# A change to a kernel

A Trainium2 kernel in raw Bass. Each change is traced through the code before it is run; then its result is given, and at the end why.

## The kernel

This version passes the check below. Parts that the changes do not touch are left out, as marked.

~~~python
from contextlib import ExitStack
import concourse.bass as bass
from concourse import mybir
F32 = mybir.dt.float32
F32R = mybir.dt.float32r
I32 = mybir.dt.int32
ALU = mybir.AluOpType
ACT = mybir.ActivationFunctionType
AX_X = mybir.AxisListType.X
P = 128
B, S, D = 8, 1024, 512
HD, MEM = 128, 64
WIDTH = 2048
KT = D // P
HALF = 512
TILES = S // P
HTILES = HALF // P
CH = WIDTH // P
# ... lines 19 to 21 left out
SCALE = HD ** -0.5
EPS = 1e-5
# ... lines 24 to 30 stand in the diff
NJ = len(JOBS)
BANKS = 8
U_KS, U_KL, U_VL, U_VS = 0, 2, 4, 6
T_QL, T_QS, T_MEM, T_PRED = range(4)
def wait_alone(eng, sem, value, passed):
    eng.wait_ge(sem, value)
    eng.sem_inc(passed, 1)
# ... lines 38 to 41 left out
def build(nc, x, w, out):
    xnT_d = nc.dram_tensor("xnT_scratch", [2 * B, P, KT, 2, HALF], F32)
    kv_d = nc.dram_tensor("kv_scratch", [B, P, 8, 2, HALF], F32)
    tile_d = nc.dram_tensor("tile_scratch", [B * TILES, P, 2, 4, P], F32)
    ffn_d = nc.dram_tensor("ffn_scratch", [CH, P, 2, 2, D], F32)
    with ExitStack() as outer:
        def sb(name, shape, dt):
            return outer.enter_context(nc.sbuf_tensor(name, shape, dt))
# ... lines 50 to 70 stand in the diff
        def sem(name):
            return ctx.enter_context(nc.semaphore(name))
        wp_hi = sb("wp_hi", [P, KT, 8 * P], F32R)
        wp_lo = sb("wp_lo", [P, KT, 8 * P], F32R)
        sm = sb("sm", [P, 7, P], F32)
        sm_hi = sb("sm_hi", [P, 7, P], F32R)
        sm_lo = sb("sm_lo", [P, 7, P], F32R)
        bkT = sb("bkT", [P, 2, MEM], F32)
        bkT_s = sb("bkT_s", [P, 2, 2, MEM], F32R)
# ... lines 80 to 87 stand in the diff
        b_mo = sb("b_mo", [P, 1], F32)
        xin = sb("xin1", [P, HTILES, D], F32)
# ... lines 90 to 94 left out
        xn = sb("xn", [P, HTILES, D], F32)
# ... lines 96 to 107 left out
        we = sb("we", [P, HTILES, 2, MEM], F32)
# ... lines 109 to 112 left out
        ffn = sb("ffn", [P, 2, 2, D], F32R)
# ... lines 114 to 118 left out
        rows_in = sem("rows_in")
# ... lines 120 to 123 left out
        kv_l = sem("kv1_l")
        tiles_l = sem("tiles_l")
# ... lines 126 to 132 stand in the diff
        bkT_split = sem("bkT_split")
        bm_ps = sem("bm_ps")
# ... lines 135 to 152 left out
        sp_passed, pe_passed = sem("sp1_passed"), sem("pe_passed")
# ... lines 154 to 169 left out
        with nc.Block() as block:
            @block.sync
            def _(sp):
                sp.dma_start(xin[:, :, :], x[0, 0:HALF, :].rearrange("(t p) d -> p t d", p=P)).then_inc(x_in, 16)
# ... lines 174 to 176 left out
                for k in range(KT):
                    pairs = wp[:, k, 2 * P:8 * P].rearrange("p (i h n) -> p i h n", h=2, n=P)
                    for head, weights in enumerate((w["local_qkv_w"], w["sparse_qkv_w"])):
# ... lines 180 to 184 left out
                sp.dma_start(sm[:, 0:2, :], w["mem_out_w"].rearrange("(k p) n -> p k n", p=P)).then_inc(sm_in, 16)
                sp.dma_start(sm[:, 2:4, :], w["pred1_w"].rearrange("p (k n) -> p k n", k=2)).then_inc(sm_in, 16)
                sp.dma_start(sm[:, 4:6, :], w["pred2_w"].rearrange("(k p) n -> p k n", p=P)).then_inc(sm_in, 16)
                sp.dma_start(sm[0:MEM, 6, :], w["memory_bank"]).then_inc(sm_in, 16)
                sp.dma_start(b_pi[:, :], column("pred_in_b")).then_inc(sm_in, 16)
                sp.dma_start(b_p2[:, :], column("pred2_b")).then_inc(sm_in, 16)
                sp.dma_start(b_mo[:, :], column("mem_out_b")).then_inc(sm_in, 16)
# ... lines 192 to 200 stand in the diff
                sp.dma_start(xin[:, :, :], x[0, HALF:S, :].rearrange("(t p) d -> p t d", p=P)).then_inc(x_in, 16)
                def load_ffn(chunk):
                    raw = ffn[:, :, LOW, :].bitcast(F32)
                    sp.dma_start(raw[:, W1, :].rearrange("p (k n) -> p k n", n=P),
                                 w["w1"].rearrange("(k p) n -> p k n", p=P)[:, :, bass.ds(chunk * P, P)])\
                        .then_inc(ffn_in, 16)
                    sp.dma_start(raw[:, W2, :], w["w2"].rearrange("(c p) n -> p c n", p=P)
                                 [:, bass.ds(chunk, 1), :].rearrange("p c n -> p (c n)")).then_inc(ffn_in, 16)
                load_ffn(0)
                def steps(b):
                    for hh in range(2):
                        n = 2 * b + hh
                        nb = (b + 1) & (B - 1)
                        wait_alone(sp, xn_ready, n + 2, sp_passed)
                        sp.dma_start(xin[:, :, :],
                                     x[bass.ds(nb, 1), hh * HALF:(hh + 1) * HALF, :]
# ... lines 217 to 225 left out
                        wait_alone(sp, kv_l, 4 * n + 2, sp_passed)
                        store_kv(0)
                        wait_alone(sp, ffn_l, n + 1, sp_passed)
                        sp.dma_start(ffn_d[bass.ds(n, 1), :, :, :, :].rearrange("a p i s n -> p (a i s n)"),
                                     ffn[:, :, :, :].bitcast(F32).rearrange("p i s n -> p (i s n)")).then_inc(ffn_st, 16)
                        wait_alone(sp, tiles_l, 4 * n + 4, sp_passed)
                        sp.dma_start(tile_d[bass.ds(n * HTILES, HTILES), :, :, :, :]
# ... lines 233 to 235 left out
                        wait_alone(sp, ffn_st, 16 * n + 16, sp_passed)
                        load_ffn((n + 1) & (CH - 1))
                        wait_alone(sp, kv_l, 4 * n + 4, sp_passed)
                        store_kv(2)
                steps(0)
                with sp.Fori(1, B) as b:
                    steps(b)
                sp.wait_ge(xnT_st, 16 * 2 * B)
                sp.wait_ge(kv_st, 16 * 4 * B)
                sp.wait_ge(tiles_st, 16 * 2 * B)
                sp.wait_ge(ffn_st, 16 * 2 * B)
# ... lines 247 to 266 stand in the diff
                                    (ww_lo[:, k - KT, :], ww[:, k - KT, :], ww_hi[:, k - KT, :]))
                    pool.tensor_tensor(lo_, src, hi.bitcast(F32), ALU.subtract).then_inc(w_split, 1)
                def left(value, hi, ready):
                    pool.tensor_tensor(value, value.bitcast(F32), hi.bitcast(F32), ALU.subtract).then_inc(ready, 1)
                def steps(b):
                    for hh in range(2):
                        n = 2 * b + hh
                        for name, slot in (("ql", T_QL), ("qs", T_QS), ("kl", "kl"), ("ks", "ks"), ("p2", T_PRED),
# ... lines 275 to 278 left out
                            elif name in ("v01", "v23"):
                                c = slice(2 * P * slot, 2 * P * (slot + 1))
# ... lines 281 to 290 left out
            def _(act):
# ... lines 292 to 309 left out
                for k in range(KT):
                    nc.scalar.activation(ww_hi[:, k, :], ww[:, k, :], ACT.Copy).then_inc(w_h, 1)
# ... lines 312 to 383 left out
            def _(dve):
                def subtract(out, value, hi):
                    return nc.vector.tensor_tensor(out, value, hi.bitcast(F32), ALU.subtract)
                def layer_norm(n):
# ... lines 388 to 405 left out
                    for _ in range(NEWTON):
                        link(nc.vector.tensor_tensor(nt[:, :], rstd[:, :], rstd[:, :], ALU.mult))
                        link(nc.vector.tensor_tensor(nt[:, :], nt[:, :], var[:, :], ALU.mult))
                        link(nc.vector.scalar_tensor_tensor(out=rstd[:, :], in0=nt[:, :], scalar=1.5, in1=rstd[:, :],
                                                            op0=ALU.add, op1=ALU.mult))
                    for t in range(HTILES):
                        last = nc.vector.tensor_scalar(xn[:, t, :], xin[:, t, :], mv[:, t, 0:1],
                                                       rstd[:, t:t + 1], ALU.subtract, ALU.mult)
# ... lines 414 to 416 left out
                dve.wait_ge(consts, CONSTS)
                nc.vector.tensor_copy(sm_hi[:, :, :], sm[:, :, :]).then_inc(sm_split, 1)
                dve.wait_ge(sm_split, 1)
                subtract(sm_lo[:, :, :], sm[:, :, :], sm_hi[:, :, :]).then_inc(sm_split, 1)
                for k in range(KT):
                    dve.wait_ge(bank_read, k + 1)
                    subtract(xnT[:, 0, k, LOW, :], xnT32[:, k, :], xnT[:, 0, k, HI, :])\
                        .then_inc(xlo_ready, 1)
                dve.wait_ge(bkT_out, 1)
# ... lines 426 to 439 stand in the diff
                        n = 2 * b + hh
                        for name, slot in (("mp", XP), ("pi", PIN)):
                            dve.wait_ge(bank_read, done(n, name))
                            subtract(act_lo[:, slot, :], act32[:, slot, :], act_hi[:, slot, :]).then_inc(lo_ready, 1)
                        dve.wait_ge(job_done, done(n, "ms"))
                        part = ps[:, bank(hh, "ms"), :].rearrange("p (t i m) -> p t i m", i=2, m=MEM)
                        nc.vector.tensor_copy(mscore[:, :, :], part[:, :, 1, :]).then_inc(ms_step, 1)
                        dve.wait_ge(ms_step, 2 * n + 1)
                        nc.vector.tensor_tensor(mscore[:, :, :], mscore[:, :, :], part[:, :, 0, :], ALU.add)\
# ... lines 449 to 464 left out
                        subtract(act_hi[MEM:P, WT, :], act32[MEM:P, WT % 2, :], act_hi[MEM:P, WT, :]).then_inc(lo_ready, 1)
                        dve.wait_ge(ghi_ready, n + 1)
                        subtract(gelu_lo[:, :, :], gelu[:, :, :], gelu_hi[:, :, :]).then_inc(lo_ready, 1)
                        for k in range(KT):
                            dve.wait_ge(bank_read, done(n, f"tr{k}"))
                            subtract(xnT[:, 1 - hh, k, LOW, :], xnT32[:, k, :], xnT[:, 1 - hh, k, HI, :]).then_inc(xlo_ready, 1)
# ... lines 471 to 475 left out
            def _(pe):
# ... lines 477 to 481 left out
                pe.wait_ge(consts, CONSTS)
# ... lines 483 to 486 left out
                nc.tensor.transpose(ps[:, BANKS - 1, 0:MEM], sm[0:MEM, 6, :], ident[0:MEM, 0:MEM]).then_inc(bkT_ps, 1)
# ... lines 488 to 493 left out
                def steps(b):
                    for hh in range(2):
                        n = 2 * b + hh
                        for name in JOBS:
# ... lines 498 to 539 left out
                            elif name == "mo":
# ... lines 541 to 546 left out
                                last = nc.tensor.matmul(dst, bm_lo[0:MEM, :], act_hi[0:MEM, WT, :], start=False,
                                                        stop=True)
                            elif name in ("v01", "v23"):
                                v = slice(VL * P, (VS + 1) * P)
                                for tt in range(2):
                                    t = 2 * int(name == "v23") + tt
                                    c = slice(t * P, (t + 1) * P)
# ... lines 554 to 560 left out
                                last = transposes(int(name[2]), bk)
                            last.then_inc(job_done, 1)
# ... lines 563 to 569 stand in the diff
    with ExitStack() as ctx:
        def sb(name, shape, dt):
            return ctx.enter_context(nc.sbuf_tensor(name, shape, dt))
        def sem(name):
            return ctx.enter_context(nc.semaphore(name))
# ... lines 575 to 577 left out
        w1 = sb("w1s", [P, W1_RING, 2, D], F32R)
        w2 = sb("w2s", [P, W2_RING, 2, D], F32R)
# ... lines 580 to 596 left out
        pT_s = sb("pT_s", [P, TILES, 2, 2, P], F32R)
        at = sb("at", [P, 2 * P], F32)
        at_hi = sb("at_hi", [P, 2, 2 * P], F32R)
# ... lines 600 to 606 stand in the diff
        acc = ctx.enter_context(nc.psum_tensor("acc", [P, HTILES, D], F32))
        w1_in = [sem(f"w1_in{j}") for j in range(W1_RING)]
# ... lines 609 to 615 stand in the diff
        pT_h, pT_l = sem("pT_h"), sem("pT_l")
        at_h, at_l = sem("at_h"), sem("at_l")
        f1_done = sem("f1_done")
        f2_done = sem("f2_done")
        ffn_done = sem("ffn_done")
# ... lines 621 to 626 left out
        tanh_ready = sem("tanh_ready")
# ... lines 628 to 633 left out
        nml_ready = sem("nml_ready")
        masked = sem("masked")
# ... lines 636 to 647 stand in the diff
        with nc.Block() as block:
            @block.sync
            def _(sp):
                def load_w1(C, c):
                    if not known_first(C, W1_RING):
                        wait_alone(sp, f1_done, C - W1_RING + 1, sp_passed)
                    sp.dma_start(w1[:, c % W1_RING, :, :].bitcast(F32).rearrange("p s n -> p (s n)"),
                                 ffn_d[c % CH, :, W1, :, :].rearrange("p s n -> p (s n)"))\
                        .then_inc(w1_in[c % W1_RING], 16)
                def load_w2(C, c):
                    if not known_first(C, W2_RING):
                        wait_alone(sp, f2_done, C - W2_RING + 1, sp_passed)
                    sp.dma_start(w2[:, c % W2_RING, :, :].bitcast(F32).rearrange("p s n -> p (s n)"),
                                 ffn_d[c % CH, :, W2, :, :].rearrange("p s n -> p (s n)"))\
                        .then_inc(w2_in[c % W2_RING], 16)
                def load_kv(unit, src):
                    sp.dma_start(kv[:, unit:unit + 2, :, :].bitcast(F32).rearrange("p u s n -> p (u s n)"),
                                 kv_d[bass.ds(src, 1), :, unit:unit + 2, :, :]
                                 .rearrange("a p u s n -> p (a u s n)")).then_inc(kv_in[unit], 16)
                def load_xn(h, parity, src):
                    if not known_first(h, 2):
                        wait_alone(sp, f1_done, CH * (h - 1), sp_passed)
                    for k in range(KT):
                        sp.dma_start(xnT[:, parity, k, :, :].bitcast(F32).rearrange("p s n -> p (s n)"),
                                     xnT_d[bass.ds(src, 1), :, k, :, :].rearrange("a p s n -> p (a s n)"))\
                            .then_inc(xnT_in[parity][k], 16)
                def load_tl(m, T, src):
                    if not known_first(m, TL_RING):
                        wait_alone(sp, mix_done, m - TL_RING + 1, sp_passed)
                    sp.dma_start(tl[:, T % TL_RING, :, :, :].bitcast(F32).rearrange("p i s n -> p (i s n)"),
                                 tile_d[bass.ds(src, 1), :, :, :, :].rearrange("a p i s n -> p (a i s n)"))\
                        .then_inc(tl_in[T % TL_RING], 16)
                load_tl(0, 0, 0)
                load_kv(U_KS, 0)
                load_w1(0, 0)
                load_xn(0, 0, 0)
                load_w1(1, 1)
                load_kv(U_KL, 0)
# ... lines 686 to 698 stand in the diff
                                 gate[:, T % HTILES, :]).then_inc(out_st[T % HTILES], 16)
                def slots(b):
                    nb = (b + 1) & (B - 1)
                    for T in range(TILES):
                        m, C = b * TILES + T, b * BC + T * HC
                        c = T * HC
# ... lines 705 to 712 stand in the diff
                            load_kv(U_KS, nb)
                        if T == 0 and not known_first(b, 1):
                            wait_alone(sp, pv_done, m - 1, sp_passed)
                            load_kv(U_VL, b)
# ... lines 717 to 723 left out
                        if T == TILES - 1:
                            wait_alone(sp, sl_done, m + 1, sp_passed)
                            load_kv(U_KL, nb)
# ... lines 727 to 730 left out
                        if T == 0 and not known_first(b, 1):
                            wait_alone(sp, pv_done, m, sp_passed)
                            load_kv(U_VS, b)
                        load_w2(C + 5, c + 5)
                        if T % 2 == 0:
# ... lines 736 to 749 stand in the diff
            def _(act):
                def sparse_scores(m, parity):
                    act.wait_ge(ss_done, m + 1)
                    if not known_first(m, 2):
                        act.wait_ge(masked, m - 1)
                    nc.scalar.activation(sc[:, parity, :], scores[:, :], ACT.Copy, scale=SCALE).then_inc(sc_ready, 1)
                def chunk(C, c):
                    act.wait_ge(f1_done, C + 1)
                    if not known_first(C, 2):
                        act.wait_ge(h_l, C - 1)
                        act.wait_ge(f2_done, C - 1)
                    bias = b1[:, c % CH:c % CH + 1]
                    nc.scalar.activation(h32[:, c % 2, :], hid[:, :], ACT.Relu, bias=bias)
                    nc.scalar.activation(h_hi[:, c % 2, :], hid[:, :], ACT.Relu, bias=bias).then_inc(h_h, 1)
                def transposed(g, t):
                    i = 2 * g + t
                    act.wait_ge(tr_done, i + 1)
                    for j in range(2):
                        if not known_first(i, 1):
                            act.wait_ge(pT_l, 2 * i - 1 + j)
                        c = slice(j * 512, (j + 1) * 512)
# ... lines 771 to 774 left out
                def head_out(g, head):
                    act.wait_ge(pv_done, g + 1)
                    if not known_first(g, 1):
# ... lines 778 to 789 stand in the diff
                def sparse_exponents(m, T):
                    act.wait_ge(nms_ready, m + 1)
                    nc.scalar.activation(prob[:, 1 + T % 2, :], sc[:, T % 2, :], ACT.Exp,
                                         bias=nms[:, T % 2:T % 2 + 1]).then_inc(es_ready, 1)
                def local_probabilities(m):
                    act.wait_ge(nml_ready, m + 1)
                    nc.scalar.activation(prob[:, 0, :], scores[:, :], ACT.Exp, bias=nml[:, :], scale=SCALE,
                                         accum_out=sums[:, 0:1]).then_inc(el_ready, 1)
                    act.wait_ge(invl_ready, m + 1)
                    nc.scalar.activation(prob[:, 0, :], prob[:, 0, :], ACT.Copy, scale=inv[:, 0:1])\
                        .then_inc(pl_ready, 1)
                def slots(b):
                    for T in range(TILES):
                        m, C, c = b * TILES + T, b * BC + T * HC, T * HC
                        h = 2 * b + T // HTILES
                        some = not known_first(m, 1)
                        sparse_scores(m, T % 2)
                        chunk(C, c)
# ... lines 808 to 826 stand in the diff
                        chunk(C + 3, c + 3)
                        if T % 2 == 1:
                            head_out(m - 1, 0)
                slots(0)
                with act.Fori(1, B) as b:
                    slots(b)
                last = B * TILES - 1
# ... lines 834 to 841 stand in the diff
                    return nc.gpsimd.tensor_tensor(out_, value, hi_.bitcast(F32), ALU.subtract).then_inc(ready, 1)
# ... lines 843 to 845 left out
                def transposed(g, t):
                    i = 2 * g + t
                    for j in range(2):
                        pool.wait_ge(pT_h, 2 * i + j + 1)
                        half = slice(j * HTILES, (j + 1) * HTILES)
# ... lines 851 to 855 left out
                def residual(m, T):
                    t = T % HTILES
                    pool.wait_ge(gate_ready, m + 1)
                    pool.wait_ge(mix_ready, m + 1)
# ... lines 860 to 867 stand in the diff
                        m, C, c = b * TILES + T, b * BC + T * HC, T * HC
                        some = not known_first(m, 1)
                        chunk(C, c)
                        if some:
                            transposed(m - 1, 0)
                        chunk(C + 1, c + 1)
                        if T % 2 == 0:
                            if some:
                                transposed(m - 1, 1)
                            chunk(C + 2, c + 2)
                            if some:
                                head_out(m - 1, 1)
                            if not known_first(m, HTILES):
                                residual(m - HTILES, T)
                        else:
                            if not known_first(m, HTILES):
# ... lines 884 to 890 left out
                with pool.Fori(1, B) as b:
                    slots(b)
                last = B * TILES - 1
                transposed(last, 0)
                transposed(last, 1)
                residual(last - 3, TILES - 4)
                head_out(last, 1)
                for T in range(HTILES + 1, TILES):
                    residual((B - 1) * TILES + T, T)
            @block.vector
            def _(dve):
                def apply_threshold(m, T):
                    dve.wait_ge(step, 1 + STEPS * (T + 1))
                    dve.wait_ge(es_ready, m + 1)
                    nc.vector.scalar_tensor_tensor(out=prob[:, 1 + T % 2, :], in0=sc[:, T % 2, :], scalar=kth[:, :],
                                                   in1=prob[:, 1 + T % 2, :], op0=ALU.is_ge, op1=ALU.mult,
# ... lines 907 to 918 stand in the diff
                        dve.wait_ge(prod_ready, m - 1)
                    nc.vector.scalar_tensor_tensor(out=mixed[:, t % 2, :], in0=o[:, :], scalar=0.5, in1=half_bias[:, :],
                                                   op0=ALU.mult, op1=ALU.add).then_inc(mix_ready, 1)
                def full_max(m):
# ... lines 923 to 925 left out
                    nc.vector.tensor_scalar(nml[:, :], mxl[:, :], -SCALE, None, ALU.mult).then_inc(nml_ready, 1)
                def full_inverse(m):
                    dve.wait_ge(el_ready, m + 1)
# ... lines 929 to 935 stand in the diff
                        return done[0]
# ... lines 937 to 940 left out
                    for r in range(ROUNDS):
                        own = slice(8 * r, 8 * r + 8)
                        dve.wait_ge(step, l_step)
                        l_step = count(nc.vector.max(top_l[:, own], larger[:, :]))
                        if r < ROUNDS_S:
# ... lines 946 to 955 stand in the diff
                            full_inverse(m)
# ... lines 957 to 963 left out
                        if r == 0:
                            nc.vector.tensor_scalar(nms[:, T % 2:T % 2 + 1], top_l[:, 0:1], -1.0, None, ALU.mult)\
# ... lines 966 to 969 left out
                                                           ALU.min))
# ... lines 971 to 979 stand in the diff
                        if not known_first(m, 1):
                            apply_threshold(m - 1, (T - 1) % TILES)
                        if T == 0:
                            if not known_first(m, 1):
# ... lines 984 to 987 left out
                slots(0)
# ... lines 989 to 995 stand in the diff
            def _(pe):
                def f1(C, c, h):
                    pe.wait_ge(w1_in[c % W1_RING], (16 // W1_RING) * (C - c % W1_RING) + 16)
                    if not known_first(C, 1):
                        pe.wait_ge(h_h, C)
                    r, parity = c % W1_RING, (c // CH) % 2
                    for k in range(KT):
                        if c % CH == 0:
                            pe.wait_ge(xnT_in[parity][k], 8 * (h - parity) + 16)
                        n = slice(k * P, (k + 1) * P)
                        last = product(nc, hid[:, :], w1[:, r, HI, n], w1[:, r, LOW, n],
                                       xnT[:, parity, k, HI, :], xnT[:, parity, k, LOW, :], k == 0, k == KT - 1)
                    last.then_inc(f1_done, 1)
                def f2(C, c, h):
                    pe.wait_ge(h_l, C + 1)
                    r = c % W2_RING
                    pe.wait_ge(w2_in[r], (16 // W2_RING) * (C - r) + 16)
# ... lines 1013 to 1027 stand in the diff
                                       tl[:, r, LOW, slot, :], kv[:, unit + j, HI, :], kv[:, unit + j, LOW, :],
                                       True, True)
                    last.then_inc(done, 1)
                def transposes(own):
                    for j in range(TILES):
                        last = nc.tensor.transpose(scores[:, j * P:(j + 1) * P], prob[:, own, j * P:(j + 1) * P],
                                                   ident[:, :])
                    last.then_inc(tr_done, 1)
                def head_out(g, unit):
                    for j in range(TILES):
                        if j % HTILES == 0:
                            pe.wait_ge(pT_l, 4 * g + 3 + j // HTILES)
                        u, c = unit + j // HTILES, slice((j % HTILES) * P, (j % HTILES + 1) * P)
                        last = product(nc, o[:, 0:2 * P], kv[:, u, HI, c], kv[:, u, LOW, c], pT_s[:, j, HI, :, :],
                                       pT_s[:, j, LOW, :, :], j == 0, j == TILES - 1)
                    last.then_inc(pv_done, 1)
                def mix(m, r):
                    n = slice((r % 2) * P, (r % 2 + 1) * P)
                    for j in range(2):
                        product(nc, o[:, :], at_hi[:, j, n], at_lo[:, j, n], ww_hi[:, j, :], ww_lo[:, j, :],
                                j == 0, False)
                    for j in (T_MEM, T_PRED):
                        last = product(nc, o[:, :], tl[:, r, HI, j, :], tl[:, r, LOW, j, :], ww_hi[:, j, :],
                                       ww_lo[:, j, :], False, j == T_PRED)
                    last.then_inc(mix_done, 1)
# ... lines 1053 to 1057 left out
                def slots(b):
                    for T in range(TILES):
                        m, C, c = b * TILES + T, b * BC + T * HC, T * HC
                        h, t = 2 * b + T // HTILES, T % HTILES
                        some = not known_first(m, 1)
# ... lines 1063 to 1079 left out
                        f1(C + 1, c + 1, h)
                        if T % 2 == 0:
                            if some:
# ... lines 1083 to 1086 left out
                            f1(C + 2, c + 2, h)
                            if some:
# ... lines 1089 to 1092 left out
                            if some:
                                if not known_first(m, 3):
                                    pe.wait_ge(mix_ready, m - 2)
                                if T == 2:
# ... lines 1097 to 1106 stand in the diff
                            f2(C, c, h)
                            if not known_first(m, 2):
                                pe.wait_ge(mix_ready, m - 2)
                                mix(m - 2, (T - 2) % TL_RING)
                            f1(C + 2, c + 2, h)
# ... lines 1112 to 1114 left out
                            f1(C + 3, c + 3, h)
                            if not known_first(m, 2):
                                pe.wait_ge(mix_ready, m - 1)
                            if T == 1:
                                pe.wait_ge(kv_in[U_VL], 16 * b + 16)
                            head_out(g, U_VL)
                        f2(C + 2, c + 2, h)
                slots(0)
                with pe.Fori(1, B) as b:
# ... lines 1124 to 1163 left out
~~~

## The check

Each version is built for the chip and then run in the instruction-level simulator with its race detector on. The run must end, and the outputs must be finite and agree with the reference within bounds. A version can fail by a data race, a semaphore race, a deadlock, NaN or inf, wrong values, a read of memory that it has not written, or a refusal by the build. The simulator fills memory that was never written with NaN and refuses most reads of bytes that still belong to an earlier tile.

## Change 1, to the kernel above

~~~diff
--- before.py
+++ after.py
@@ -24,7 +24,6 @@
 LOWEST, HIGHEST = -3.0e38, 3.0e38
 RSQRT_SEED = float(0x5F3759DF)
 NEWTON = 3
-LO_ROW = 32
 MP, PI, QL, QS, KL, KS, VL, VS = range(8)
 JOBS = ["mp", "pi", "ql", "ms", "p1a", "p1b", "qs", "wt", "kl", "ks", "p2",
         "tr0", "tr1", "tr2", "tr3", "mo", "v01", "v23"]
@@ -50,21 +49,20 @@
         ident = sb("ident", [P, P], F32)
         ww_hi = sb("ww_hi", [P, KT, D], F32R)
         ww_lo = sb("ww_lo", [P, KT, D], F32R)
-        rows = sb("rows", [P, D], F32R)
-        pick = sb("pick", [P, P], F32R)
+        b2 = sb("b2", [P, D], F32)
         half_bias = sb("half_bias", [P, D], F32)
         b1 = sb("b1", [P, CH], F32)
-        stage1(nc, x, w, xnT_d, kv_d, tile_d, ffn_d, ident, ww_hi, ww_lo, rows, pick, half_bias, b1)
-        stage2(nc, x, xnT_d, kv_d, tile_d, ffn_d, ident, ww_hi, ww_lo, rows, pick, half_bias, b1, out)
+        stage1(nc, x, w, xnT_d, kv_d, tile_d, ffn_d, ident, ww_hi, ww_lo, b2, half_bias, b1)
+        stage2(nc, x, xnT_d, kv_d, tile_d, ffn_d, ident, ww_hi, ww_lo, b2, half_bias, b1, out)
 HI, LOW = 0, 1
 W1, W2 = 0, 1
-def stage1(nc, x, w, xnT_d, kv_d, tile_d, ffn_d, ident, ww_hi, ww_lo, rows, pick, half_bias, b1):
+def stage1(nc, x, w, xnT_d, kv_d, tile_d, ffn_d, ident, ww_hi, ww_lo, b2, half_bias, b1):
     XP, PIN, WT = range(3)
     LO = ["xp", "pin", "wt", "gelu"]
     KV_SLOT = {"ks": 0, "kl": 1}
     PER = 2 * NJ
     SM_LOADS = 9
-    CONSTS = 7
+    CONSTS = 3
     with ExitStack() as ctx:
         def sb(name, shape, dt):
             return ctx.enter_context(nc.sbuf_tensor(name, shape, dt))
@@ -80,8 +78,6 @@
         bm = sb("bm", [P, P], F32)
         bm_hi = sb("bm_hi", [P, P], F32R)
         bm_lo = sb("bm_lo", [P, P], F32R)
-        pick32 = sb("pick32", [P, P], F32)
-        rows32 = sb("rows32", [P, D], F32)
         b_pi = sb("b_pi", [P, 1], F32)
         b_p1 = sb("b_p1", [P, 2], F32)
         b_p2 = sb("b_p2", [P, 1], F32)
@@ -126,7 +122,6 @@
         consts = sem("consts")
         w_h = sem("w_h")
         w_split = sem("w_split")
-        rows_h = sem("rows_h")
         sm_split = sem("sm_split")
         bkT_ps = sem("bkT_ps")
         bkT_out = sem("bkT_out")
@@ -192,9 +187,7 @@
                 with nc.allow_non_contiguous_dma(reason="biases by column"):
                     sp.dma_start(b_p1[:, :], w["pred1_b"].rearrange("(k p) -> p k", p=P)).then_inc(sm_in, 16)
                     sp.dma_start(b1[:, :], w["b1"].rearrange("(k p) -> p k", p=P)).then_inc(sm_in, 16)
-                sp.wait_ge(consts, 1)
-                for row in (0, LO_ROW):
-                    sp.dma_start(rows32[row:row + 1, :], w["b2"].rearrange("(a n) -> a n", a=1)).then_inc(rows_in, 16)
+                sp.dma_start(b2[:, :], w["b2"].partition_broadcast(P)).then_inc(rows_in, 16)
                 sp.dma_start(half_bias[:, :], w["warboss_b"].partition_broadcast(P)).then_inc(rows_in, 16)
                 sp.dma_start(ww[:, :, :], w["warboss_w"].rearrange("(k p) n -> p k n", p=P)).then_inc(ww_in, 16)
                 sp.wait_ge(xn_ready, 1)
@@ -247,20 +240,12 @@
                 sp.wait_ge(ffn_in, 32 * (2 * B + 1))
             @block.gpsimd
             def _(pool):
-                pool.memset(rows32[:, :], 0.0).then_inc(consts, 1)
+                pool.memset(sm[MEM:P, 6, :], 0.0).then_inc(consts, 1)
                 pool.wait_ge(consts, 1)
-                pool.memset(sm[MEM:P, 6, :], 0.0).then_inc(consts, 1)
+                pool.memset(ident[:, :], 0.0).then_inc(consts, 1)
                 pool.wait_ge(consts, 2)
-                pool.memset(ident[:, :], 0.0).then_inc(consts, 1)
-                pool.wait_ge(consts, 3)
-                pool.memset(pick32[:, :], 0.0).then_inc(consts, 1)
-                pool.wait_ge(consts, 4)
                 pool.affine_select(out=ident[:, :], in_=ident[:, :], compare_op=ALU.not_equal, fill=1.0,
                                    base=0, pattern=[[-1, P]], channel_multiplier=1).then_inc(consts, 1)
-                for i, row in enumerate((0, LO_ROW)):
-                    pool.wait_ge(consts, 5 + i)
-                    pool.affine_select(out=pick32[:, :], in_=pick32[:, :], compare_op=ALU.not_equal, fill=1.0,
-                                       base=-row, pattern=[[0, P]], channel_multiplier=1).then_inc(consts, 1)
                 for k in range(2 * KT):
                     pool.wait_ge(w_h, k + 1)
                     lo_, src, hi = ((wp_lo[:, k, :], wp[:, k, :], wp_hi[:, k, :]) if k < KT else
@@ -426,14 +411,8 @@
                 subtract(bkT_s[:, 1, :, :], bkT[:, :, :], bkT_s[:, 0, :, :]).then_inc(bkT_split, 1)
                 dve.wait_ge(bm_out, 1)
                 subtract(bm_lo[:, :], bm[:, :], bm_hi[:, :]).then_inc(bm_split, 1)
-                dve.wait_ge(rows_in, 16 * 3)
-                dve.wait_ge(consts, CONSTS)
-                nc.vector.tensor_copy(pick[:, :], pick32[:, :])
+                dve.wait_ge(rows_in, 16 * 2)
                 nc.vector.tensor_scalar(half_bias[:, :], half_bias[:, :], 0.5, None, ALU.mult)
-                nc.vector.tensor_copy(rows[:, :], rows32[:, :]).then_inc(rows_h, 1)
-                dve.wait_ge(rows_h, 1)
-                lo_rows = slice(LO_ROW, 2 * LO_ROW)
-                subtract(rows[lo_rows, :], rows32[lo_rows, :], rows[lo_rows, :])
                 layer_norm(1)
                 def steps(b):
                     for hh in range(2):
@@ -563,7 +542,7 @@
                 steps(0)
                 with pe.Fori(1, B) as b:
                     steps(b)
-def stage2(nc, x, xnT_d, kv_d, tile_d, ffn_d, ident, ww_hi, ww_lo, rows, pick, half_bias, b1, out):
+def stage2(nc, x, xnT_d, kv_d, tile_d, ffn_d, ident, ww_hi, ww_lo, b2, half_bias, b1, out):
     HC = CH // HTILES
     BC = 2 * CH
     W1_RING, W2_RING, TL_RING = 2, 4, 4
@@ -600,7 +579,8 @@
         at_lo = sb("at_lo", [P, 2, 2 * P], F32R)
         mixed = sb("mixed", [P, 2, D], F32)
         gate = sb("gate", [P, HTILES, D], F32)
-        xin = sb("xin", [P, D], F32)
+        xin = sb("xin", [P, 2, D], F32)
+        th = sb("th", [P, D], F32)
         scores = ctx.enter_context(nc.psum_tensor("scores", [P, S], F32))
         hid = ctx.enter_context(nc.psum_tensor("hid", [P, HALF], F32))
         o = ctx.enter_context(nc.psum_tensor("o", [P, D], F32))
@@ -609,7 +589,7 @@
         w2_in = [sem(f"w2_in{j}") for j in range(W2_RING)]
         kv_in = {U_KS: sem("ks_in"), U_KL: sem("kl_in"), U_VL: sem("vl_in"), U_VS: sem("vs_in")}
         xnT_in = [[sem(f"xnT_in{j}{k}") for k in range(KT)] for j in range(2)]
-        xr_in = sem("xr_in")
+        xr_in = [sem(f"xr_in{j}") for j in range(2)]
         tl_in = [sem(f"tl_in{j}") for j in range(TL_RING)]
         out_st = [sem(f"out_st{t}") for t in range(HTILES)]
         h_h, h_l = sem("h_h"), sem("h_l")
@@ -636,12 +616,14 @@
         invs_ready = sem("invs_ready")
         invl_ready = sem("invl_ready")
         gate_ready = sem("gate_ready")
+        sum_ready = sem("sum_ready")
         mix_ready = sem("mix_ready")
         prod_ready = sem("prod_ready")
         fin_ready = sem("fin_ready")
         sp_passed, dve_passed = sem("sp_passed"), sem("dve_passed")
-        R_GATES = 2
-        R_MAX, R_INVERSE, R_MIX = (5, 3), (6, 4), (11, 7)
+        R_SUMS, R_GATE = 2, 4
+        R_MAX, R_INVERSE = (5, 3), (6, 4)
+        R_MIX_EVEN, R_MIX_ODD = 1, 7
         STEPS = 2 + (2 * ROUNDS - 1) + (2 * ROUNDS_S - 1) + 2
         def known_first(v, least):
             return isinstance(v, int) and v < least
@@ -686,13 +668,11 @@
                 for c in range(W2_RING - 1):
                     load_w2(c, c)
                 load_tl(1, 1, 1)
-                load_kv(U_VL, 0)
-                load_kv(U_VS, 0)
                 def load_x(m, b, T):
-                    if not known_first(m, 1):
-                        wait_alone(sp, fin_ready, m, sp_passed)
-                    sp.dma_start(xin[:, :], x[bass.ds(b, 1), T * P:(T + 1) * P, :]
-                                 .rearrange("a p n -> p (a n)")).then_inc(xr_in, 16)
+                    if not known_first(m, 2):
+                        wait_alone(sp, fin_ready, m - 1, sp_passed)
+                    sp.dma_start(xin[:, T % 2, :], x[bass.ds(b, 1), T * P:(T + 1) * P, :]
+                                 .rearrange("a p n -> p (a n)")).then_inc(xr_in[T % 2], 16)
                 def store(m, b, T):
                     wait_alone(sp, fin_ready, m + 1, sp_passed)
                     sp.dma_start(out[bass.ds(b, 1), T * P:(T + 1) * P, :].rearrange("a p n -> p (a n)"),
@@ -705,8 +685,8 @@
                         def finished():
                             if not known_first(m, HTILES):
                                 store(m - 4, b if T >= 4 else b - 1, (T - 4) % TILES)
-                            if not known_first(m, HTILES - 1):
-                                load_x(m - 3, b if T >= 3 else b - 1, (T - 3) % TILES)
+                            if not known_first(m, 2):
+                                load_x(m - 2, b if T >= 2 else b - 1, (T - 2) % TILES)
                             load_tl(m + 2, T + 2, m + 2 if T < TILES - 2 else nb * TILES + T + 2 - TILES)
                         if T == TILES - 1:
                             wait_alone(sp, ss_done, m + 1, sp_passed)
@@ -736,14 +716,17 @@
                             finished()
                         load_w1(C + 5, c + 5)
                         load_w2(C + 6, c + 6)
+                        if T == 0 and known_first(b, 1):
+                            load_kv(U_VL, 0)
+                            load_kv(U_VS, 0)
                 slots(0)
                 with sp.Fori(1, B) as b:
                     slots(b)
                 for T in range(HTILES, TILES):
                     m = (B - 1) * TILES + T
                     store(m, B - 1, T)
-                    if T < TILES - 1:
-                        load_x(m + 1, B - 1, T + 1)
+                    if T < TILES - 2:
+                        load_x(m + 2, B - 1, T + 2)
                 for t in range(HTILES):
                     sp.wait_ge(out_st[t], 16 * 2 * B)
             @block.scalar
@@ -778,12 +761,12 @@
                         act.wait_ge(at_l, g)
                     nc.scalar.activation(at[:, :], o[:, 0:2 * P], ACT.Copy)
                     nc.scalar.activation(at_hi[:, head, :], o[:, 0:2 * P], ACT.Copy).then_inc(at_h, 1)
-                def gates(h):
-                    for t in range(HTILES):
-                        act.wait_ge(ffn_done, HTILES * h + t + 1)
-                        if not known_first(h, 1):
-                            act.wait_ge(out_st[t], 16 * h)
-                        nc.scalar.activation(gate[:, t, :], acc[:, t, :], ACT.Tanh, scale=0.5).then_inc(tanh_ready, 1)
+                def gates(m, t):
+                    act.wait_ge(sum_ready, m + 1)
+                    if not known_first(m, 1):
+                        act.wait_ge(gate_ready, m)
+                    nc.scalar.activation(th[:, :], gate[:, t, :], ACT.Tanh,
+                                         scale=0.5).then_inc(tanh_ready, 1)
                 def sparse_probabilities(m, own):
                     act.wait_ge(invs_ready, m + 1)
                     nc.scalar.activation(prob[:, own, :], prob[:, own, :], ACT.Copy, scale=inv[:, 1:2]).then_inc(ps_ready, 1)
@@ -808,19 +791,21 @@
                         if some:
                             sparse_probabilities(m - 1, 1 + (T - 1) % 2)
                             transposed(m - 1, 0)
-                        if T % HTILES == 0 and some:
-                            gates(h - 1)
                         chunk(C + 1, c + 1)
                         if T % 2 == 0:
                             if some:
                                 transposed(m - 1, 1)
                             sparse_exponents(m, T)
+                            if not known_first(m, HTILES):
+                                gates(m - HTILES, T % HTILES)
                             chunk(C + 2, c + 2)
                             local_probabilities(m)
                             if some:
                                 head_out(m - 1, 1)
                         else:
                             sparse_exponents(m, T)
+                            if not known_first(m, HTILES):
+                                gates(m - HTILES, T % HTILES)
                             local_probabilities(m)
                             chunk(C + 2, c + 2)
                             transposed(m - 1, 1)
@@ -834,8 +819,11 @@
                 sparse_probabilities(last, 1 + last % 2)
                 transposed(last, 0)
                 transposed(last, 1)
-                gates(2 * B - 1)
+                for t in range(2):
+                    gates(last - HTILES + 1 + t, t)
                 head_out(last, 1)
+                for t in range(2, HTILES):
+                    gates(last - HTILES + 1 + t, t)
             @block.gpsimd
             def _(pool):
                 def lo(out_, value, hi_, ready):
@@ -860,8 +848,8 @@
                     nc.gpsimd.tensor_tensor(gate[:, t, :], gate[:, t, :], mixed[:, t % 2, :], ALU.mult)\
                         .then_inc(prod_ready, 1)
                     pool.wait_ge(prod_ready, m + 1)
-                    pool.wait_ge(xr_in, 16 * m + 16)
-                    nc.gpsimd.tensor_tensor(gate[:, t, :], gate[:, t, :], xin[:, :], ALU.add)\
+                    pool.wait_ge(xr_in[T % 2], 8 * (m - T % 2) + 16)
+                    nc.gpsimd.tensor_tensor(gate[:, t, :], gate[:, t, :], xin[:, T % 2, :], ALU.add)\
                         .then_inc(fin_ready, 1)
                 def slots(b):
                     for T in range(TILES):
@@ -907,12 +895,19 @@
                                                    accum_out=sums[:, 1:2]).then_inc(masked, 1)
                     dve.wait_ge(masked, m + 1)
                     nc.vector.reciprocal(inv[:, 1:2], sums[:, 1:2]).then_inc(invs_ready, 1)
-                def gates(h):
+                def sums_of_half(h):
                     for t in range(HTILES):
-                        dve.wait_ge(tanh_ready, HTILES * h + t + 1)
-                        nc.vector.scalar_tensor_tensor(out=gate[:, t, :], in0=gate[:, t, :], scalar=1.0,
-                                                       in1=acc[:, t, :], op0=ALU.add, op1=ALU.mult)\
-                            .then_inc(gate_ready, 1)
+                        if t < HTILES - 1:
+                            dve.wait_ge(ffn_done, (HTILES - 1) * h + t + 1)
+                        else:
+                            dve.wait_ge(f2_done, CH * (h + 1))
+                        if not known_first(h, 1):
+                            dve.wait_ge(out_st[t], 16 * h)
+                        nc.vector.tensor_tensor(gate[:, t, :], acc[:, t, :], b2[:, :], ALU.add).then_inc(sum_ready, 1)
+                def gates(m, t):
+                    dve.wait_ge(tanh_ready, m + 1)
+                    nc.vector.scalar_tensor_tensor(out=gate[:, t, :], in0=th[:, :], scalar=1.0, in1=gate[:, t, :],
+                                                   op0=ALU.add, op1=ALU.mult).then_inc(gate_ready, 1)
                 def mix(m, t):
                     dve.wait_ge(mix_done, m + 1)
                     if not known_first(m, 2):
@@ -929,7 +924,7 @@
                     nc.vector.reciprocal(inv[:, 0:1], sums[:, 0:1]).then_inc(invl_ready, 1)
                 def search(m, T, b):
                     done = [1 + STEPS * T]
-                    r_max, r_inverse, r_mix = R_MAX[T % 2], R_INVERSE[T % 2], R_MIX[T % 2]
+                    r_max, r_inverse = R_MAX[T % 2], R_INVERSE[T % 2]
                     def count(ins):
                         ins.then_inc(step, 1)
                         done[0] += 1
@@ -946,10 +941,15 @@
                             own_s = slice(1 + 8 * r, 9 + 8 * r)
                             dve.wait_ge(step, s_step)
                             s_step = count(nc.vector.max(top_s[:, own_s], smaller[:, :]))
-                        if r == r_mix and not known_first(m, 2):
-                            mix(m - 2, (T - 2) % HTILES)
-                        if r == R_GATES:
-                            gates_of_half(m, T, b)
+                        if T % 2 == 1 and not known_first(m, 2):
+                            if r == R_MIX_EVEN:
+                                mix(m - 3, (T - 3) % HTILES)
+                            if r == R_MIX_ODD:
+                                mix(m - 2, (T - 2) % HTILES)
+                        if r == R_SUMS and T % HTILES == 0 and not known_first(m, 1):
+                            sums_of_half(2 * b + T // HTILES - 1)
+                        if r == R_GATE and not known_first(m, HTILES):
+                            gates(m - HTILES, T % HTILES)
                         if r == r_max:
                             full_max(m)
                         if r == r_inverse:
@@ -971,9 +971,6 @@
                     dve.wait_ge(step, merged)
                     count(nc.vector.tensor_reduce(kth[:, :], ranked[:, :], AX_X, ALU.max))
                     assert done[0] == 1 + STEPS * (T + 1)
-                def gates_of_half(m, T, b):
-                    if T % HTILES == 0 and not known_first(m, 1):
-                        gates(2 * b + T // HTILES - 1)
                 def slots(b):
                     for T in range(TILES):
                         m = b * TILES + T
@@ -989,7 +986,9 @@
                 with dve.Fori(1, B) as b:
                     slots(b)
                 apply_threshold(B * TILES - 1, TILES - 1)
-                gates(2 * B - 1)
+                sums_of_half(2 * B - 1)
+                for t in range(HTILES):
+                    gates((B - 1) * TILES + HTILES + t, t)
                 mix(B * TILES - 2, HTILES - 2)
                 mix(B * TILES - 1, HTILES - 1)
             @block.tensor
@@ -1013,15 +1012,14 @@
                     start = c % CH == 0
                     for t in range(HTILES):
                         if start and not known_first(C, 1):
-                            pe.wait_ge(gate_ready, HTILES * (h - 1) + t + 1)
+                            pe.wait_ge(sum_ready, HTILES * (h - 1) + t + 1)
                         last = product(nc, acc[:, t, :], h_hi[:, c % 2, t * P:(t + 1) * P],
                                        h_lo[:, c % 2, t * P:(t + 1) * P], w2[:, r, HI, :], w2[:, r, LOW, :],
-                                       start, False)
+                                       start, c % CH == CH - 1)
                         if t == HTILES - 1:
                             last.then_inc(f2_done, 1)
-                        if c % CH == CH - 1:
-                            nc.tensor.matmul(acc[:, t, :], pick[:, :], rows[:, :], start=False, stop=True)\
-                                .then_inc(ffn_done, 1)
+                        elif c % CH == CH - 1:
+                            last.then_inc(ffn_done, 1)
                 def head_scores(r, slot, unit, done):
                     for j in range(2):
                         last = product(nc, scores[:, j * 512:(j + 1) * 512], tl[:, r, HI, slot, :],
@@ -1097,10 +1095,10 @@
                                     pe.wait_ge(kv_in[U_VS], 16 * b + 16)
                                 head_out(g, U_VS)
                             f2(C + 1, c + 1, h)
+                            f1(C + 3, c + 3, h)
                             if some:
                                 pe.wait_ge(at_l, g + 1)
                                 mix(m - 2, (T - 2) % TL_RING)
-                            f1(C + 3, c + 3, h)
                         else:
                             pe.wait_ge(pT_h, 4 * g + 2)
                             head_scores(T % TL_RING, T_QL, U_KL, sl_done)
~~~

### Trace

1. Inventory in diff order.
 - `LO_ROW` goes. `rows`, `pick` become `b2 [P, D]` F32; `pick32`, `rows32`, `rows_h` go; `CONSTS` 7→3.
 - SP stage 1: one broadcast DMA into `b2` on `rows_in`; the `consts` wait goes.
 - Pool constants: two memsets and one select. DVE: `rows_in` wait 48→32, row splitting gone.
 - Stage 2: `xin` gets two slots, `th [P, D]` is new, `xr_in` becomes a pair, `sum_ready` is new.
 - SP: first V loads move to the end of slot 0; `load_x` runs two tiles ahead; tail changed.
 - ACT: `gates(m, t)` per tile into `th`. Pool: residual uses `xin[:, T % 2, :]`.
 - DVE: `sums_of_half`, per-tile `gates`, both mixes in odd slots. PE: bias matmul removed, `ffn_done` only for t<3, `f1(C + 3)` before the even mix.

2. Constants. Increments on `consts`: sm memset (1), ident memset after wait 1 (2), `affine_select` after wait 2 (3). Three equals `CONSTS`. The Trainium skill warns that consecutive Pool instructions are not a barrier between Q7 cores; the wait at 2 covers ident. The removed SP wait guarded only the memset of `rows32`, which no longer exists.

3. `rows_in` receives 16 from `b2` and 16 from `half_bias`. DVE waits 32, the full total, so neither DMA can be partial. `b2` is first read in stage 2, behind this wait and the block's end. The in-place halving of `half_bias` loses its trailing `rows_h` wait; its reader is DVE `mix` in the second block, on the same side of the block end that the old unsignalled `rows` subtraction relied on for PE, and `layer_norm(1)` puts many waited steps between.

4. Space. Stage 1 shrinks. Stage 2 gains 4 KiB and loses 0.5 KiB. Tiles inferable: kv 32, xnT 32, w1 8, w2 16, tl 16, sc 8, prob 12, pT_s 16, at family 5, mixed 4, gate 8, xin 4, th 2, h family 12, ww 16, ident/b2/half_bias 4.5: 195.5 KiB. The hidden scratch (`larger`, `smaller`, the fp32 transposed copy) has no printed shape, so the total cannot be formed. About 8 more would still be under the 208 KiB usable on trn2, but this remains a residual risk.

5. PE accumulation. Chunk 15 of half h: t=0,1,2 raise `ffn_done` to 3h+1..3h+3; t=3 raises `f2_done` to 16(h+1). DVE waits `(HTILES - 1) * h + t + 1` and `CH * (h + 1)`. For h=0: 1,2,3 and 16; for h=15: 46,47,48 and 256. They match. Matmuls complete in order, so `last` covers its product. Each t is its own 2 KiB bank, so DVE reading bank 0 while PE writes bank 1 is no collision. Stop now falls on the final product, and start still clears each bank.

6. Can the next half overwrite acc early? PE waits `sum_ready, HTILES * (h - 1) + t + 1`; for h=1, 1..4. DVE raises it on finishing each read. ACT no longer reads acc, so that wait is enough.

7. Gate buffer. `sums_of_half(h)` overwrites gate[t] after `out_st[t] >= 16h`. Tile 4(h-1)+t is finished and stored in slot 4h+t; sums run in slot 4h+4. Example h=1, slot 8: stores of tiles 0..3 were issued in slots 4..7. Satisfied without depending on later DVE work. ACT tanh waits `sum_ready, m + 1`; DVE `gates` waits `tanh_ready, m + 1`. That chain also covers the DVE read of its own sum.

8. Is `th` single-buffered safely? ACT tanh of m waits `gate_ready, m`, the DVE read of tile m-1. Tile 0 skips it. The write-after-read is closed there.

9. `xin`. Load M waits `fin_ready, M - 1`, meaning residual M-2, the slot's last reader, completed. Loads: 0 in slot 2, 1 in slot 3, 2 in slot 4 (`fin_ready` 1). Residual 0 runs in slot 4, after load 0. Pool wait `8 * (m - T % 2) + 16`: m=0→16, m=1→16, m=2→32, m=63→512, one count of 16 per load of that parity. In the slots residual's T is that of the slot four after the tile, in the tail the tile's own: same parity. After slot 63, load 61 is issued; tail T=4,5 loads 62 and 63. All 64 are present.

10. Mix order. Even slot m: PE mix(m-2); DVE reads it in odd slot m+1, r=1. PE in odd slot 3 waits `mix_ready, m - 2`=1, so mix(0) has left `o` before mix(1) starts; then waits 2 before `head_out(g, U_VL)`. DVE slot 3 supplies mix(0) at r=1 and mix(1) at r=7. Slot 4's VS head_out waits 2, already met. For slot 63: tiles 60 and 61; the tail does 62 and 63. No tile is skipped or doubled.

11. Does that cycle? In odd slot m, mix(m-2) at r=7 needs `prod_ready` m-3, the product of m-4. That needs `gates(m-4)` at r=4, before r=7, and mix m-4, done in slot m-2. ACT emits the tanh after `sparse_exponents`, which needs only DVE r=0, and before local probabilities. Odd `full_max` at r=3 needs only head scores, which PE issues before its mix wait. Open.

12. Even slot, T=4: DVE r=2 waits f2 of chunk 15, whose inputs come from slot 3; it releases PE's f2(16), then ACT tanh, then DVE r=4. ACT had to finish `chunk(C + 1)`, requiring f2 of C-1 only, and second transposes, printed before `f1(C + 2)`. DVE max at r=5 and inverse at r=6 precede ACT local probabilities and its head_out, hence Pool residual. No arrow runs backwards.

13. SP. Even `finished()` waits residual m-4 and, through `load_tl`, PE mix(m-2), now after `f1(C + 3)`. Only `load_w1(C + 5)` and `load_w2(C + 6)` follow it, so chunk C+3's weights ought to be queued already; the lines for them are left out. The first V loads wait behind `load_w2(6)`, requiring f2(2), the end of PE slot 0; V is first needed in slot 1. No cycle.

14. Tail. ACT tanh 60, 61, then `head_out(last, 1)`, then 62, 63. DVE performs sums, four gates, then mix 62. Tanh 62 needs pv_done 64, for which PE needs `mix_ready` 62, met in slot 63, and Pool's transposed lows, issued before residual 60. Residual 60 has gate 60, mix_ready 61, xin 60. Then mix 62 (prod 61), residual 61, mix 63 (prod 62: tile 61, mix_ready 62) follow. PE's tail is left out; the old ACT tail already required final f2 before its head_out.

15. Values: sum = acc+b2, tanh(sum/2)+1 times sum, times half the mix: same algebra as before. The sum takes one PSUM and one SBUF input, legal on DVE; `th` and gate start in one quadrant.

16. Weighing: no fault stands. The riskiest new access is the late DVE read of `o` in the next odd slot, closed by `pe.wait_ge(mix_ready, m - 2)` before the odd mix. What remains is the unprinted stage 2 space and unseen SP order. The forecast is a pass.

Verdict before the run: it passes the check (chance of passing: 82 in 100).

### Result

The version passed the check. It also gave the right result on a Trainium2 chip.

## Why change 1 passed

A near version deadlocked:

~~~text
DeadlockException: Deadlock detected!
simulate(): machine quiescent with 34 timeline(s) still parked — deadlock:
  core 0 I-2385: parked on SemWait { wait: SyncWait { sync_type: semaphore, id: 201, ant_name: Some("fin_ready"), wait_mode: sem_ge_imm, wait_value: Some(2), wait_reg: None }, receive_overhead_ns: 0 }
  core 0 I-3275: parked on SemWait { wait: SyncWait { sync_type: semaphore, id: 196, ant_name: Some("invl_ready"), wait_mode: sem_ge_imm, wait_value: Some(6), wait_reg: None }, receive_overhead_ns: 8 }
[cut]
~~~

From that version to this one:

~~~diff
--- before.py
+++ after.py
@@ -805,7 +805,7 @@
                         else:
                             sparse_exponents(m, T)
-                            local_probabilities(m)
                             if not known_first(m, HTILES):
                                 gates(m - HTILES, T % HTILES)
+                            local_probabilities(m)
                             chunk(C + 2, c + 2)
                             transposed(m - 1, 1)
~~~

The easiest place to break is the odd slot, where ACT and DVE exchange results both ways. In `search`, at `r == 4`, DVE issues `gates(m - HTILES, ...)` before `full_inverse(m)`, because `R_GATE` and `R_INVERSE[1]` are both 4 and the gate test stands first. DVE `gates` waits for `tanh_ready`. ACT's `local_probabilities(m)` waits for `invl_ready`, which only `full_inverse(m)` raises. ACT must therefore issue the tanh first.

In this version ACT's odd branch does so: `gates(m - HTILES, T % HTILES)` precedes `local_probabilities(m)`. That tanh needs `sum_ready` from an earlier slot (tile 1's sum is made in slot 4 at `r == 2`) and `gate_ready` for the tile before.

The near version had the two ACT calls swapped. The first odd slot with gates is m = 5. ACT parks at `invl_ready` value 6, as the message prints. DVE is then likely parked at `tanh_ready` value 2, before the inverse; the visible message does not name that wait. Tile 1 gets no gate, so `fin_ready` stays at 1 and an instruction waits for 2, as printed. Even slots put the gate at 4 and the inverse at 6, and ACT issues the tanh first there too. The rule comes from the code: each engine meets its waits in program order, so the two must not each wait for something that the other issues only after its own blocked wait.

The trace in hindsight. The forecast was right. Step 11 decided it: ACT emits the tanh after `sparse_exponents` "and before local probabilities", so DVE's gate at `r == 4` can always be met. It named `full_max` at `r == 3` but not `full_inverse`, which shares `r == 4` with the gate and is the wait that closes the near version's cycle. Step 12 is wrong on one order: the inverse at `r == 6` does not precede ACT's local probabilities, since `full_inverse` waits for `el_ready`, which the exponent inside `local_probabilities` raises; it precedes only that function's second activation. Step 12 also calls the second transposes printed before `f1(C + 2)`, but PE's lines there are left out. Neither slip changes the verdict. Step 4 left the space total unformed over unprinted shapes; the build settles it. Steps 13 and 14 leaned on left-out loads and PE's left-out tail; the finished run settles both for this program.

To carry over. When a per-tile exchange is threaded into two engines' streams, list each engine's waits and increments within one slot, including calls that share a round number, and check that neither engine waits for something the other issues only after its own blocked wait.
